# A change to a kernel

A Trainium2 kernel in raw Bass. Each change is traced through the code before it is run; then its result is given, and at the end why.

## The inputs

From the reference program:

~~~python
kernel_name = 'mk_adj_ffn_d4_adj_r2_64be09'
~~~

The reference program's inputs, by name, type and shape:

~~~text
x: float32 [128, 128, 128]
adj: float32 [128, 128, 128]
L0_gnn_W: float32 [128, 128]
L0_gnn_b: float32 [128]
L0_gnn_alpha: float32 []
L0_ffn_Wg: float32 [128, 8]
L0_ffn_bg: float32 [8]
L0_ffn_bias: float32 [8]
L0_ffn_W1: float32 [8, 128, 256]
L0_ffn_b1: float32 [8, 256]
L0_ffn_W2: float32 [8, 256, 128]
L0_ffn_b2: float32 [8, 128]
L1_gnn_W_rel: float32 [128, 128]
L1_gnn_b_rel: float32 [128]
L1_gnn_W_root: float32 [128, 128]
L1_gnn_ln_gamma: float32 [128]
L1_gnn_ln_beta: float32 [128]
L1_ffn_W1: float32 [128, 512]
L1_ffn_b1: float32 [512]
L1_ffn_Wg: float32 [512, 8]
L1_ffn_bg: float32 [8]
L1_ffn_Wd: float32 [8, 512, 128]
L1_ffn_bd: float32 [8, 128]
L2_gnn_gamma: float32 [128]
L2_gnn_beta: float32 [128]
L2_gnn_W_self: float32 [128, 128]
L2_gnn_W_neigh: float32 [128, 128]
L2_ffn_attention_mask: float32 [8, 1, 1, 2048]
L2_ffn_wr: float32 [128, 1]
L2_ffn_br: float32 [1]
L2_ffn_w1: float32 [128, 512]
L2_ffn_b1: float32 [512]
L2_ffn_w2: float32 [512, 128]
L2_ffn_b2: float32 [128]
L3_gnn_W1: float32 [5, 128, 256]
L3_gnn_b1: float32 [5, 256]
L3_gnn_W2: float32 [5, 256, 128]
L3_gnn_b2: float32 [5, 128]
L3_gnn_fusion_w: float32 [5]
L3_ffn_W_gat: float32 [128, 16]
L3_ffn_att_src: float32 [4, 4]
L3_ffn_att_dst: float32 [4, 4]
L3_ffn_b_gat: float32 [16]
L3_ffn_ln_gamma: float32 [16]
L3_ffn_ln_beta: float32 [16]
L3_ffn_W1: float32 [4, 128, 256]
L3_ffn_b1: float32 [4, 256]
L3_ffn_W2: float32 [4, 256, 128]
L3_ffn_b2: float32 [4, 128]
L3_ffn_edge_index: int32 [2, 524288]
~~~

## The kernel

This version passes the check below. Parts that the changes do not touch are left out, as marked.

~~~python
from contextlib import ExitStack
import concourse.bass as bass
import numpy as np
from concourse import mybir
F32, BF16 = mybir.dt.float32, mybir.dt.bfloat16
I32, U32 = mybir.dt.int32, mybir.dt.uint32
ALU, ACT, AX = mybir.AluOpType, mybir.ActivationFunctionType, mybir.AxisListType
P = 128
B, N, D = 128, 128, 128
NODES = B * N
EDGES = 524288
G = 4
NET_TURNS = B // G
NORMS = 10
HIDS, YS = 24, 16
# ... lines 16 to 25 left out
BIG, HUGE = 1e30, 3e38
# ... lines 27 to 48 stand in the diff
        ("L3_ffn_att_src", HE), ("L3_ffn_att_dst", HE), ("L3_ffn_b_gat", HE), ("L3_ffn_ln_gamma", HE),
# ... lines 50 to 61 left out
def build(nc, x_in, adj_in, adjT_in, edges, rows_in_dram, consts_in, expert_biases, mats, out):
# ... lines 63 to 69 stand in the diff
    carry_rows = nc.dram_tensor("carry_rows", (P, 2 * CARRY), F32).ap()
    with ExitStack() as ctx:
        def sb(name, shape, dt=F32, stack=ctx):
            return stack.enter_context(nc.sbuf_tensor(name, shape, dt))
        def bank(name, shape=(P, 512)):
            return ctx.enter_context(nc.psum_tensor(name, list(shape), F32))
        def sem(name):
            return ctx.enter_context(nc.semaphore(name))
        T = bank("T")
# ... lines 79 to 86 stand in the diff
        for name, n in CONSTS:
            const[name] = consts[:, at:at + n]
            at += n
        ident, iota, before, earlier, falling, cut_row = (
# ... lines 91 to 97 left out
        (wt0, wg0, w1_0, w2_0, w_rel, w_root, w1_1, wg1, wd_1, w_self, w_neigh, wr, w1_2, w2_2, w1_3, w2_3, w_gat,
         w1_4, w2_4, b1_0, b1_1, b1_2, b1_3, b1_4) = (mat[name] for name, _ in MATS)
        b2_0 = sb("b2_0", [G * 8, G * D])
# ... lines 101 to 108 stand in the diff
        eps = sb("eps", [P, 1])
        one = sb("one", [P, 1])
# ... lines 111 to 119 stand in the diff
        ZT, NBT, AGT = (sb(n, [P, G * N]) for n in ("ZT", "NBT", "AGT"))
# ... lines 121 to 140 left out
        bits = sb("bits", [P, CHUNK], I32)
        bitsf = bits[:, :].bitcast(F32)
        with ExitStack() as sorting:
            POS_t = sb("POS", [P, TILES], F32, sorting)
            VAL_t = sb("VAL", [P, TILES], F32, sorting)
# ... lines 146 to 163 stand in the diff
        owner_row = sb("owner_row", [P, ROW])
        end_place, end_part = sb("end_place", [P, P], I32), sb("end_part", [P, P], I32)
# ... lines 166 to 182 left out
        denominator = sb("denominator", [P, G, HEADS])
        agg = sb("agg", [P, G, HE])
        tail_gate = sb("tail_gate", [P, G, EXPERTS])
        scattered = [sem(f"scattered{i}") for i in range(4)]
        indices_loaded = [sem(f"indices_loaded{i}") for i in range(2)]
        gathered = [sem(f"gathered{i}") for i in range(2)]
        states_stored = [sem(f"states_stored{i}") for i in range(2)]
        vector_ticks, variance_ready, deviation_ready, vector_steps = (
            sem(n) for n in ("vector_ticks", "variance_ready", "deviation_ready", "vector_steps"))
        outputs_ready, outputs_used, adj_loaded, adj_rows_used = (
            sem(n) for n in ("outputs_ready", "outputs_used", "adj_loaded", "adj_rows_used"))
        degrees_ready, degree_roots_ready, x_loaded, results_stored = (
            sem(n) for n in ("degrees_ready", "degree_roots_ready", "x_loaded", "results_stored"))
# ... lines 196 to 213 left out
        pre_ready, softplus_steps, joint_mixed_ready, joint_mixed_copied = (
            sem(n) for n in ("pre_ready", "softplus_steps", "joint_mixed_ready", "joint_mixed_copied"))
        joint_hidden_ready, joint_hidden_done, joint_values_ready, joint_values_copied = (
            sem(n) for n in ("joint_hidden_ready", "joint_hidden_done", "joint_values_ready", "joint_values_copied"))
        joints_stacked, joints_ready, edges_loaded, loops_made = (
# ... lines 219 to 258 stand in the diff
            link(ins)
            eng.sem_inc(vector_ticks, 1)
# ... lines 261 to 278 left out
        def vector_network(eng, t, slot):
            count = [0]
            def link(ins):
                ins.then_inc(vector_steps, 1)
                count[0] += 1
                eng.wait_ge(vector_steps, t * NET_STEPS + count[0])
# ... lines 285 to 429 left out
            for k, name in enumerate(("L3_ffn_att_src", "L3_ffn_att_dst")):
# ... lines 431 to 434 left out
                    link(ins)
# ... lines 436 to 442 stand in the diff
            def evacuate(k, dst):
                eng.wait_ge(turned, t * 8 + k)
                eng.activation(dst[:, :], T[:, :], ACT.Copy).then_inc(turned_copied, 1)
            def hidden(n, func, bias):
                eng.wait_ge(hidden_ready, t * HIDS + n + 1)
                eng.activation(HT[:, n % 4, :], HP[n % 2][:, :], func, bias=bias).then_inc(hidden_done, 1)
            def gate_columns(k):
                eng.wait_ge(gates_turned, t * 2 + k)
                eng.activation(CT[:, :], T[0:G * 8, 0:P], ACT.Copy).then_inc(gate_columns_ready, 1)
            eng.wait_ge(degrees_ready, t + 1)
# ... lines 453 to 480 stand in the diff
            evacuate(6, NBT)
# ... lines 482 to 485 left out
            eng.wait_ge(softplus_steps, t * 2 + 1)
# ... lines 487 to 496 stand in the diff
            eng.wait_ge(joint_mixed_ready, t + 1)
            eng.activation(UT[:, :], T[:, 0:GROUPS * GJ], ACT.Copy).then_inc(joint_mixed_copied, 1)
# ... lines 499 to 509 left out
        def tensor_network(eng, t, slot):
# ... lines 511 to 517 left out
            def hidden(n, w, src):
                if n >= 2:
                    eng.wait_ge(hidden_done, t * HIDS + n - 1)
                eng.matmul(HP[n % 2][:, :], w, src[:, :], start=True, stop=True).then_inc(hidden_ready, 1)
# ... lines 522 to 645 left out
        def hold(eng, sem, value, ticks):
            eng.wait_ge(sem, value)
            eng.sem_inc(ticks, 1)
# ... lines 649 to 659 left out
        def sync_network(eng, t, more=True):
            if more:
                hold(eng, adj_rows_used, t + 1, sync_ticks)
                load_adj(eng, t + 1)
                hold(eng, x_used, t + 1, sync_ticks)
                load_x(eng, t + 1)
                hold(eng, mixed2_ready, t + 1, sync_ticks)
                load_adjT(eng, t + 1)
            hold(eng, joints_ready, t + 1, sync_ticks)
            for g in range(G):
                eng.dma_start(ZS[g * JOINTS:(g + 1) * JOINTS, :], Z[0:JOINTS, g, :]).then_inc(joints_stacked, 16)
            if more:
                hold(eng, joint_degrees_ready, t + 1, sync_ticks)
                load_blocks(eng, t + 1)
            hold(eng, fused_ready, t + 1, sync_ticks)
            for g in range(G):
                eng.dma_start(FB[:, g, :], F[g * JOINTS:(g + 1) * JOINTS, :]).then_inc(fused_back, 16)
            hold(eng, table_ready, t + 1, sync_ticks)
            eng.dma_start(table[bass.ds(t * G * N, G * N), :].rearrange("(g n) c -> n g c", g=G),
                          TAB[:, :, :]).then_inc(results_stored, 16)
# ... lines 680 to 686 stand in the diff
            link(eng.tensor_copy(VAL.bitcast(I32)[:, 0:LOOPS], loop_ids[:, :]))
            for c in range(0, TILES, CHUNK):
                cs = slice(c, c + CHUNK)
                link(eng.tensor_scalar(bits[:, :], POS.bitcast(I32)[:, cs], 7, None, ALU.logical_shift_right))
                link(eng.tensor_copy(high[:, cs], bits[:, :]))
                link(eng.tensor_scalar(bits[:, :], POS.bitcast(I32)[:, cs], 127, None, ALU.bitwise_and))
# ... lines 693 to 701 stand in the diff
        def vector_count(eng, t):
            for u in range(UNROLL):
                b = u % 2
                eng.wait_ge(pairs_counted, t * UNROLL + max(u - 1, 0) + FREE)
                onehot_of(eng, OH[:, b, :, :], digit, t * (4 * UNROLL) + 4 * u)
                onehot_of(eng, OH2[:, b, :, :], high, t * (4 * UNROLL) + 4 * u).then_inc(pairs_ready, 1)
        def tensor_count(eng, t):
            for u in range(UNROLL):
                b = u % 2
                eng.wait_ge(pairs_ready, t * UNROLL + u + 1)
                for k in range(4):
                    ins = eng.matmul(T[:, 0:P], OH[:, b, :, k], OH2[:, b, :, k], start=False, stop=False,
                                     skip_group_check=True)
                ins.then_inc(pairs_counted, 1)
        def vector_bases(eng, link):
# ... lines 717 to 821 stand in the diff
                link(eng.tensor_tensor(begun[:, :, :], first_place[:, :].unsqueeze(1).broadcast_to([P, OWN, P]), cuts,
# ... lines 823 to 902 left out
        def vector_scan_turn(eng, t, more=True):
            count = [0]
            def link(ins):
                ins.then_inc(scan_steps, 1)
                count[0] += 1
                eng.wait_ge(scan_steps, t * SCAN_STEPS + count[0] + 2)
# ... lines 909 to 919 left out
        def pool_gather(eng, t):
            for h in range(2):
                hold(eng, sources_ready, t * 2 + h + 1, pool_ticks)
                hold(eng, states_ready, t * 2 + h + FREE, pool_ticks)
                for j in range(SPAN):
                    eng.indirect_dma_start(rows_in[:, h, j * ROW:(j + 1) * ROW], None, table,
                                           bass.IndirectOffsetOnAxis(source[:, h, j:j + 1].bitcast(U32), 0),
                                           bounds_check=NODES - 1, oob_is_err=False).then_inc(gathered[h], 16)
        def load_indices(eng, t, h):
            eng.dma_start(indices[:, h, :], order_rows[:, bass.ds((t * 2 + h) * SPAN, SPAN)]).then_inc(indices_loaded[h], 16)
        def sync_scan(eng, t, more=True):
# ... lines 931 to 985 left out
            def link(ins):
                ins.then_inc(tail_steps, 1)
                count[0] += 1
                eng.wait_ge(tail_steps, t * TAIL_STEPS + count[0])
# ... lines 990 to 1080 left out
        def tensor_tail(eng, t):
            def hidden(n):
                if n >= 2:
                    eng.wait_ge(tail_hidden_done, t * 8 + n - 1 + FREE)
                eng.matmul(HP[n % 2][:, :], w1_4[:, n * D:(n + 1) * D], ZT[:, :], start=True, stop=True)\
                    .then_inc(tail_hidden_ready, 1)
# ... lines 1087 to 1114 left out
        def sync_tail(eng, t, more=True):
# ... lines 1116 to 1121 left out
            eng.dma_start(out[bass.ds(t * G, G)].rearrange("g n d -> n g d"), XIN[:, :, :]).then_inc(out_stored, 16)
        def pool_setup(eng):
# ... lines 1124 to 1131 stand in the diff
                .then_inc(edges_loaded, 16)
            eng.dma_start(VAL.bitcast(I32)[:, LOOPS:TILES], edges[0].rearrange("(p c) -> p c", p=P))\
# ... lines 1134 to 1137 left out
            for name, _ in MATS:
                eng.dma_start(mat[name][:, :], mats[name]).then_inc(weights_loaded, 16)
            eng.wait_ge(cleared, 1)
            for tile, bias, n in ((b2_0, 0, 8), (b2_1, 1, 8), (b2_4, 2, EXPERTS)):
                for g in range(G):
                    eng.dma_start(tile[g * n:(g + 1) * n, g * D:(g + 1) * D], expert_biases[bias])\
# ... lines 1144 to 1151 stand in the diff
            eng.memset(b2_0[:, :], 0.0)
# ... lines 1153 to 1161 stand in the diff
            eng.memset(eps[:, :], EPS)
# ... lines 1163 to 1169 stand in the diff
            eng.tensor_scalar(share[:, :], fusion, share_sum[:, 0:1], None, ALU.subtract).then_inc(fusion_shifted, 1)
# ... lines 1171 to 1175 left out
# ... lines 1176 to 1212 stand in the diff
                sync_scan(sp, t)
# ... lines 1214 to 1216 left out
            sp.wait_ge(carry_ready, 1)
            sp.dma_start(carry_rows, carry_out[:, :]).then_inc(carry_stored, 16)
# ... lines 1219 to 1221 left out
            sp.wait_ge(out_stored, NET_TURNS * 16 + FREE)
            sp.wait_ge(results_stored, NET_TURNS * 48 + FREE)
            for h in range(2):
                sp.wait_ge(states_stored[h], SCAN_TURNS * 16 + FREE)
            for done in scattered:
                sp.wait_ge(done, SCATTERS * 256)
# ... lines 1228 to 1238 stand in the diff
                                    bounds_check=NODES - 1, oob_is_err=False).then_inc(owner_row_loaded, 16)
            with pool.Fori(0, SCAN_TURNS) as t:
                pool_gather(pool, t)
            for h in range(2):
                pool.wait_ge(states_stored[h], SCAN_TURNS * 16 + FREE)
            pool.wait_ge(carry_stored, 16)
            with pool.Fori(0, NET_TURNS) as t:
                pool_tail(pool, t)
        @block.scalar
# ... lines 1248 to 1256 stand in the diff
            act.activation(chain[:, 0, :], chain[:, 0, :], ACT.Exp)
            act.activation(chain[:, 2, :], chain[:, 2, :], ACT.Exp).then_inc(chain_exps_ready, 1)
# ... lines 1259 to 1261 left out
        def _(dve):
            chain_count = [0]
            def link(ins):
                ins.then_inc(vector_links, 1)
                chain_count[0] += 1
                dve.wait_ge(vector_links, chain_count[0])
            def first_link(ins, n=[0]):
# ... lines 1269 to 1288 stand in the diff
            with dve.Fori(0, SCAN_TURNS - 1) as t:
# ... lines 1290 to 1295 left out
        def _(pe):
            pe.wait_ge(bf_consts_ready, 1)
# ... lines 1298 to 1300 left out
            pe.matmul(T[:, 0:P], zeros_b[:, :], zeros_b[:, :], start=False, stop=True,
# ... lines 1302 to 1309 stand in the diff
            with pe.Fori(0, NET_TURNS) as t:
                tensor_tail(pe, t)
def kernel(**inputs):
# ... lines 1313 to 1342 left out
    tables = {
        "ident": np.eye(P, dtype=np.float32), "iota": np.tile(np.arange(P, dtype=np.float32), (P, 1)),
        "before": lower.T, "earlier": lower, "falling": np.tile(np.arange(8, 0, -1, dtype=np.float32), (P, 1)),
# ... lines 1346 to 1363 left out
~~~

## The check

Each version is built for the chip and then run in the instruction-level simulator with its race detector on. The run must end, and the outputs must be finite and agree with the reference within bounds. A version can fail by a data race, a semaphore race, a deadlock, NaN or inf, wrong values, a read of memory that it has not written, or a refusal by the build. The simulator fills memory that was never written with NaN and refuses most reads of bytes that still belong to an earlier tile.

## Change 1, to the kernel above

~~~diff
--- before.py
+++ after.py
@@ -27,22 +27,20 @@
 LOOPS = NODES // P
 TILES = LOOPS + EDGES // P
 PLACES = TILES * P
-BLOCKS = TILES // P
 WIDTH = PLACES // P
 CHUNK = TILES // 4
 UNROLL = 4
 TURNS = TILES // (4 * UNROLL)
 SCATTERS = TILES // 32
-LOOP_BIT = 1 << 21
-EMPTY = 1 << 22
 FAR = 1 << 20
 SPAN = 64
 SCAN_TURNS = WIDTH // (2 * SPAN)
 OWN = 32
+TILES_FREE = 8
 FREE = 1
 SLOTS = 22
 RANK_NETS = TURNS // SLOTS
-NET_STEPS, RANK_STEPS, SCAN_STEPS, TAIL_STEPS = 95, 5, 30, 39
+NET_STEPS, RANK_STEPS, SCAN_STEPS, TAIL_STEPS = 95, 2, 30, 39
 ROWS = [("L0_gnn_b", D), ("L0_gnn_alpha", 1), ("L0_ffn_bg", 8), ("L0_ffn_bias", 8), ("L1_gnn_ln_gamma", D),
         ("L1_gnn_ln_beta", D), ("L1_gnn_b_rel", D), ("L1_ffn_bg", 8), ("L2_gnn_gamma", D), ("L2_gnn_beta", D),
         ("L2_ffn_br", 1), ("L2_ffn_b2", D), ("L3_gnn_b2", GROUPS * D), ("L3_gnn_fusion_w", GROUPS),
@@ -63,7 +61,6 @@
     table = nc.dram_tensor("table", (NODES, ROW), F32).ap()
     x_mid = nc.dram_tensor("x_mid", (NET_TURNS, P, G * D), F32).ap()
     zT_mid = nc.dram_tensor("zT_mid", (NET_TURNS, P, G * D), F32).ap()
-    by_low = nc.dram_tensor("by_low", (PLACES, 1), F32).ap()
     order = nc.dram_tensor("order", (PLACES, 1), I32).ap()
     order_rows = order.rearrange("(p c) o -> p (c o)", p=P)
     state_rows = nc.dram_tensor("state_rows", (P, WIDTH * ROW), F32).ap()
@@ -79,8 +76,8 @@
         HP = [bank(f"HP{i}") for i in range(2)]
         Y = [bank(f"Y{i}", (P, 4, D)) for i in range(2)]
         T4 = T[:, :].rearrange("p (g d) -> p g d", g=4)
-        RP = [bank(f"RP{i}") for i in range(2)]
-        RT = bank("RT", (P, 4, P))
+        KEYS, LOOK, counter = bank("KEYS"), bank("LOOK"), bank("counter")
+        NEXT, TURNED = counter[:, 0:P], counter[:, P:3 * P].bitcast(BF16)
         consts = sb("consts", [P, CONST_TOTAL])
         at = 0
         const = {}
@@ -101,8 +98,7 @@
         b2_1 = sb("b2_1", [G * 8, G * D])
         b2_4 = sb("b2_4", [G * EXPERTS, G * D])
         wr_wide = sb("wr_wide", [P, P])
-        before_b = sb("before_b", [P, P], BF16)
-        ones_b = sb("ones_b", [P, P], BF16)
+        ident_b, ident128_b = sb("ident_b", [P, P], BF16), sb("ident128_b", [P, P], BF16)
         zeros_b = sb("zeros_b", [P, P], BF16)
         ones = sb("ones", [P, P])
         zeros = sb("zeros", [P, P])
@@ -111,9 +107,9 @@
         gate_bias0 = sb("gate_bias0", [P, 8])
         share = sb("share", [P, GROUPS])
         share_sum = sb("share_sum", [P, 1])
-        count, countT = sb("count", [P, P]), sb("countT", [P, P])
+        count = sb("count", [P, P])
         totals = sb("totals", [P, P])
-        base_low, base_high = sb("base_low", [P, P]), sb("base_high", [P, P])
+        base_high = sb("base_high", [P, P])
         first_place, last_place = sb("first_place", [P, P]), sb("last_place", [P, P])
         XIN, A, AT, X, Z, H, XS, NB, R, W, SP = (
             sb(n, [P, G, D]) for n in ("XIN", "A", "AT", "X", "Z", "H", "XS", "NB", "R", "W", "SP"))
@@ -146,18 +142,17 @@
             POS, VAL = POS_t[:, :], VAL_t[:, :]
             digit = sb("digit", [P, TILES], BF16, sorting)
             high = sb("high", [P, TILES], BF16, sorting)
-            bits2 = sb("bits2", [P, CHUNK], I32, sorting)
             loop_ids = sb("loop_ids", [P, LOOPS], I32, sorting)
             OH = sb("OH", [P, 2, P, 4], BF16, sorting)
             OH2 = sb("OH2", [P, 2, P, 4], BF16, sorting)
             iota4 = sb("iota4", [P, P, 4], BF16, sorting)
-            picked = sb("picked", [P, 4, P], F32, sorting)
-            places = sb("places", [P, 4, P], F32, sorting)
-            run = sb("run", [P, 2, P], F32, sorting)
-            place16 = sb("place16", [P, 16], F32, sorting)
-            skip16 = sb("skip16", [P, 16], F32, sorting)
+            OHT = sb("OHT", [P, 4 * P], F32, sorting)
+            picked = sb("picked", [P, 8, P], F32, sorting)
+            next_place = sb("next_place", [P, 2, P], F32, sorting)
+            place16, equal16, skip16, key16 = (sb(n, [P, 16], F32, sorting)
+                                               for n in ("place16", "equal16", "skip16", "key16"))
             stage_place = sb("stage_place", [P, 2, 16], I32, sorting)
-            stage_value = sb("stage_value", [P, 2, 16], F32, sorting)
+            stage_value = sb("stage_value", [P, 2, 16], I32, sorting)
         begun = sb("begun", [P, OWN, P], BF16)
         begun_sum = sb("begun_sum", [P, P])
         owner = sb("owner", [P, 1], I32)
@@ -219,40 +214,39 @@
             sem(n) for n in ("joints_stacked", "joints_ready", "edges_loaded", "loops_made"))
         pairs_counted, pairs_ready, counts_ready, count_copied = (
             sem(n) for n in ("pairs_counted", "pairs_ready", "counts_ready", "count_copied"))
-        sums_ready, count_turned, count_turn_copied, rank_steps = (
-            sem(n) for n in ("sums_ready", "count_turned", "count_turn_copied", "rank_steps"))
-        onehots_ready, prefixes_ready, totals_ready, ranks_taken = (
-            sem(n) for n in ("onehots_ready", "prefixes_ready", "totals_ready", "ranks_taken"))
-        places_ready, staged, blocks_turned_copied, sorted_loaded = (
-            sem(n) for n in ("places_ready", "staged", "blocks_turned_copied", "sorted_loaded"))
-        blocks_turned, begun_ready, owner_ready, owner_written = (
-            sem(n) for n in ("blocks_turned", "begun_ready", "owner_ready", "owner_written"))
-        ends_ready, owner_row_loaded, states_ready, sources_ready = (
-            sem(n) for n in ("ends_ready", "owner_row_loaded", "states_ready", "sources_ready"))
-        exponents_ready, exps_ready, scan_steps, chain_in_ready = (
-            sem(n) for n in ("exponents_ready", "exps_ready", "scan_steps", "chain_in_ready"))
-        chain_turned, chain_exponents_ready, chain_exps_ready, chain_ready = (
-            sem(n) for n in ("chain_turned", "chain_exponents_ready", "chain_exps_ready", "chain_ready"))
-        chain_back, carry_ready, node_rows_used, tail_staged = (
-            sem(n) for n in ("chain_back", "carry_ready", "node_rows_used", "tail_staged"))
-        node_rows_loaded, tail_steps, node_exponents_ready, node_exps_ready = (
-            sem(n) for n in ("node_rows_loaded", "tail_steps", "node_exponents_ready", "node_exps_ready"))
-        agg_variance_ready, agg_deviation_ready, tail_gap_ready, tail_gap_exp_ready = (
-            sem(n) for n in ("agg_variance_ready", "agg_deviation_ready", "tail_gap_ready", "tail_gap_exp_ready"))
-        tail_gate_ready, tail_x_loaded, tail_outputs_ready, tail_outputs_used = (
-            sem(n) for n in ("tail_gate_ready", "tail_x_loaded", "tail_outputs_ready", "tail_outputs_used"))
-        tail_bias_ready, out_stored, out_ready, tail_hidden_ready = (
-            sem(n) for n in ("tail_bias_ready", "out_stored", "out_ready", "tail_hidden_ready"))
-        tail_hidden_done, tail_gates_turned, tail_gate_columns_ready, tail_z_loaded = (
-            sem(n) for n in ("tail_hidden_done", "tail_gates_turned", "tail_gate_columns_ready", "tail_z_loaded"))
-        free, consts_loaded, weights_loaded, cleared = (
-            sem(n) for n in ("free", "consts_loaded", "weights_loaded", "cleared"))
+        sums_ready, places_begun, rank_steps, tile_counted = (
+            sem(n) for n in ("sums_ready", "places_begun", "rank_steps", "tile_counted"))
+        ranks_taken, onehots_ready, keys_ready, equals_taken = (
+            sem(n) for n in ("ranks_taken", "onehots_ready", "keys_ready", "equals_taken"))
+        lookups_ready, places_ready, next_copied, onehots_turned = (
+            sem(n) for n in ("lookups_ready", "places_ready", "next_copied", "onehots_turned"))
+        turned_onehots_copied, staged, begun_ready, owner_ready = (
+            sem(n) for n in ("turned_onehots_copied", "staged", "begun_ready", "owner_ready"))
+        owner_written, ends_ready, owner_row_loaded, states_ready = (
+            sem(n) for n in ("owner_written", "ends_ready", "owner_row_loaded", "states_ready"))
+        sources_ready, exponents_ready, exps_ready, scan_steps = (
+            sem(n) for n in ("sources_ready", "exponents_ready", "exps_ready", "scan_steps"))
+        chain_in_ready, chain_turned, chain_exponents_ready, chain_exps_ready = (
+            sem(n) for n in ("chain_in_ready", "chain_turned", "chain_exponents_ready", "chain_exps_ready"))
+        chain_ready, chain_back, carry_ready, node_rows_used = (
+            sem(n) for n in ("chain_ready", "chain_back", "carry_ready", "node_rows_used"))
+        tail_staged, node_rows_loaded, tail_steps, node_exponents_ready = (
+            sem(n) for n in ("tail_staged", "node_rows_loaded", "tail_steps", "node_exponents_ready"))
+        node_exps_ready, agg_variance_ready, agg_deviation_ready, tail_gap_ready = (
+            sem(n) for n in ("node_exps_ready", "agg_variance_ready", "agg_deviation_ready", "tail_gap_ready"))
+        tail_gap_exp_ready, tail_gate_ready, tail_x_loaded, tail_outputs_ready = (
+            sem(n) for n in ("tail_gap_exp_ready", "tail_gate_ready", "tail_x_loaded", "tail_outputs_ready"))
+        tail_outputs_used, tail_bias_ready, out_stored, out_ready = (
+            sem(n) for n in ("tail_outputs_used", "tail_bias_ready", "out_stored", "out_ready"))
+        tail_hidden_ready, tail_hidden_done, tail_gates_turned, tail_gate_columns_ready = (
+            sem(n) for n in ("tail_hidden_ready", "tail_hidden_done", "tail_gates_turned", "tail_gate_columns_ready"))
+        tail_z_loaded, consts_loaded, weights_loaded, cleared = (
+            sem(n) for n in ("tail_z_loaded", "consts_loaded", "weights_loaded", "cleared"))
         places_blanked, bf_consts_ready, fusion_shifted, fusion_exp_ready = (
             sem(n) for n in ("places_blanked", "bf_consts_ready", "fusion_shifted", "fusion_exp_ready"))
-        weights_ready0, carry_stored, done, vector_links = (
-            sem(n) for n in ("weights_ready0", "carry_stored", "done", "vector_links"))
-        sync_ticks, pool_ticks = (
-            sem(n) for n in ("sync_ticks", "pool_ticks"))
+        weights_ready0, carry_stored, vector_links, sync_ticks = (
+            sem(n) for n in ("weights_ready0", "carry_stored", "vector_links", "sync_ticks"))
+        pool_ticks = sem("pool_ticks")
         def vector_norms(eng, t, src, dst, k, link, last_signal=None):
             for g in range(G):
                 ins = eng.bn_stats(stats[:, g, :], src[:, g, :])
@@ -436,7 +430,7 @@
                 else:
                     ins.then_inc(table_ready, 1)
             assert count[0] == NET_STEPS, count[0]
-        def scalar_network(eng, t):
+        def scalar_network(eng, t, slot):
             def root(k):
                 eng.wait_ge(variance_ready, t * NORMS + k)
                 eng.activation(deviation[:, :], moments[:, :, 1], ACT.Sqrt, bias=eps[:, 0:1]).then_inc(deviation_ready, 1)
@@ -453,28 +447,42 @@
             eng.activation(degree_root[:, :], degree[:, :], ACT.Sqrt).then_inc(degree_roots_ready, 1)
             root(1)
             evacuate(1, ZT)
+            slot()
             root(2)
             evacuate(2, ZT)
-            for n in range(4):
+            for n in range(2):
+                hidden(n, ACT.Relu, b1_0[:, n:n + 1])
+            slot()
+            for n in range(2, 4):
                 hidden(n, ACT.Relu, b1_0[:, n:n + 1])
             eng.wait_ge(gate_gap_ready, t + 1)
             eng.activation(gap_exp[:, :], top[:, 1, :], ACT.Exp).then_inc(gate_exp_ready, 1)
-            for n in range(4, 16):
-                eng.wait_ge(outputs_ready, t * YS + n // 2 - 1)
-                hidden(n, ACT.Relu, b1_0[:, n:n + 1])
+            slot()
+            for e in range(1, 8):
+                if e < 7:
+                    for n in (2 * e + 2, 2 * e + 3):
+                        eng.wait_ge(outputs_ready, t * YS + n // 2 - 1)
+                        hidden(n, ACT.Relu, b1_0[:, n:n + 1])
+                slot()
             gate_columns(1)
             root(3)
             root(4)
             evacuate(3, ZT)
             eng.wait_ge(mixed1_ready, t + 1)
             eng.activation(AGT[:, :], Y[0][:, :, :].rearrange("p g n -> p (g n)"), ACT.Copy).then_inc(mixed1_copied, 1)
+            slot()
             root(5)
             evacuate(4, ZT)
             for n in range(4):
                 hidden(16 + n, ACT.Gelu, b1_1[:, n:n + 1])
+            slot()
             eng.wait_ge(shifted_ready, t + 1)
             eng.activation(probs[:, :, :], logits[:, :, :], ACT.Exp).then_inc(probs_ready, 1)
+            slot()
+            slot()
             gate_columns(2)
+            for e in range(2, 8):
+                slot()
             root(6)
             root(7)
             evacuate(5, ZT)
@@ -487,10 +495,12 @@
             eng.activation(soft, soft, ACT.Exp, scale=-1.0).then_inc(softplus_steps, 1)
             eng.wait_ge(softplus_steps, t * 2 + 2)
             eng.activation(soft, soft, ACT.Ln, bias=one[:, 0:1]).then_inc(softplus_ready, 1)
+            slot()
             root(8)
             evacuate(7, ZT)
             for n in range(4):
                 hidden(20 + n, ACT.Gelu_apprx_tanh, b1_2[:, n:n + 1])
+            slot()
             root(9)
             eng.wait_ge(joint_degrees_ready, t + 1)
             eng.activation(root5[:, :], deg5[:, :], ACT.Sqrt).then_inc(joint_roots_ready, 1)
@@ -680,7 +690,7 @@
             eng.dma_start(x_mid[bass.ds(t, 1)].rearrange("t p c -> p (t c)"),
                           X[:, :, :].rearrange("p g d -> p (g d)")).then_inc(results_stored, 16)
             eng.dma_start(zT_mid[bass.ds(t, 1)].rearrange("t p c -> p (t c)"), ZT[:, :]).then_inc(results_stored, 16)
-        def vector_prepare_low(eng, link):
+        def vector_prepare(eng, link):
             eng.wait_ge(edges_loaded, 32)
             eng.wait_ge(loops_made, 1)
             link(eng.tensor_copy(POS.bitcast(I32)[:, 0:LOOPS], loop_ids[:, :]))
@@ -693,9 +703,9 @@
                 link(eng.tensor_copy(digit[:, cs], bits[:, :]))
                 link(eng.tensor_scalar(bitsf, high[:, cs], 127.5, 128.0, ALU.is_gt, ALU.mult))
                 link(eng.tensor_tensor(digit[:, cs], digit[:, cs], bitsf, ALU.add))
-                link(eng.tensor_scalar(bitsf, VAL.bitcast(I32)[:, cs], float(NODES - 1), None, ALU.min))
-                link(eng.scalar_tensor_tensor(VAL[:, cs], high[:, cs], float(NODES), bitsf, ALU.mult, ALU.add))
-            link(eng.tensor_scalar(VAL[:, 0:LOOPS], VAL[:, 0:LOOPS], float(LOOP_BIT), None, ALU.add))
+            link(eng.tensor_scalar(VAL.bitcast(I32)[:, :], VAL.bitcast(I32)[:, :], NODES - 1, None, ALU.min))
+            link(eng.tensor_scalar(VAL.bitcast(I32)[:, :], VAL.bitcast(I32)[:, :], NODES - 1, None, ALU.bitwise_and))
+            link(eng.tensor_scalar(VAL.bitcast(I32)[:, 0:LOOPS], VAL.bitcast(I32)[:, 0:LOOPS], NODES, None, ALU.add))
         def onehot_of(eng, out, digits, column):
             return eng.tensor_tensor(out, iota4[:, :, :], digits[:, bass.ds(column, 4)].unsqueeze(1).broadcast_to([P, P, 4]),
                                      ALU.is_equal)
@@ -717,105 +727,103 @@
             eng.wait_ge(counts_ready, 1)
             eng.tensor_copy(count[:, :], T[:, 0:P]).then_inc(count_copied, 1)
             eng.wait_ge(sums_ready, 1)
-            for bank, base in ((Y[0], base_low), (Y[1], base_high)):
-                total = bank[:, 0, :]
-                link(eng.tensor_copy(totals[:, :], total))
-                link(eng.tensor_tensor_scan(base[:, :], totals[:, :], zeros[:, :], 0.0, ALU.add, ALU.add))
-                link(eng.tensor_tensor(base[:, :], base[:, :], totals[:, :], ALU.subtract))
+            link(eng.tensor_copy(totals[:, :], Y[1][:, 0, :]))
+            link(eng.tensor_tensor_scan(base_high[:, :], totals[:, :], zeros[:, :], 0.0, ALU.add, ALU.add))
+            link(eng.tensor_tensor(base_high[:, :], base_high[:, :], totals[:, :], ALU.subtract))
             link(eng.tensor_tensor(first_place[:, :], Y[0][:, 1, :], base_high[:, :], ALU.add))
             link(eng.tensor_tensor(last_place[:, :], first_place[:, :], count[:, :], ALU.add))
             link(eng.tensor_scalar(last_place[:, :], last_place[:, :], -1.0, None, ALU.add))
+            eng.tensor_copy(next_place[:, 0, :], first_place[:, :]).then_inc(places_begun, 1)
+            eng.wait_ge(places_begun, 1)
         def tensor_bases(eng):
             eng.wait_ge(count_copied, 1)
-            eng.transpose(T[:, 0:P], count[:, :], ident[:, :]).then_inc(count_turned, 1)
-            eng.wait_ge(count_turn_copied, 1)
-            eng.matmul(Y[0][:, 0, :], ones[:, :], countT[:, :], start=True, stop=True)
             eng.matmul(Y[1][:, 0, :], ones[:, :], count[:, :], start=True, stop=True)
             eng.matmul(Y[0][:, 1, :], before[:, :], count[:, :], start=True, stop=True).then_inc(sums_ready, 1)
-        def vector_rank(eng, t, s):
+            eng.wait_ge(places_begun, 1)
+            eng.matmul(NEXT[:, :], ident[:, :], first_place[:, :], start=True, stop=False, skip_group_check=True)
+        def vector_rank(eng, t):
             q = t * UNROLL
+            here = bass.ds(t * (4 * UNROLL), 4 * UNROLL)
             steps = [0]
             def link(ins):
                 ins.then_inc(rank_steps, 1)
                 steps[0] += 1
                 eng.wait_ge(rank_steps, t * RANK_STEPS + steps[0])
             def build(u):
-                onehot_of(eng, OH[:, u % 2, :, :], digit, (t - s * TURNS) * (4 * UNROLL) + 4 * u)\
-                    .then_inc(onehots_ready, 1)
+                eng.wait_ge(tile_counted, 4 * (q + u) + (TILES_FREE - 4))
+                if u >= 2:
+                    eng.wait_ge(ranks_taken, q + (u - 1 + FREE))
+                onehot_of(eng, OH[:, u % 2, :, :], digit, t * (4 * UNROLL) + 4 * u)
+                onehot_of(eng, OH2[:, u % 2, :, :], high, t * (4 * UNROLL) + 4 * u).then_inc(onehots_ready, 1)
             build(0)
+            eng.tensor_scalar(skip16[:, :], digit[:, here], 127.5, float(FAR), ALU.is_gt, ALU.mult)
+            link(eng.scalar_tensor_tensor(key16[:, :], high[:, here], float(P), digit[:, here], ALU.mult, ALU.add))
             for u in range(UNROLL):
                 if u + 1 < UNROLL:
                     build(u + 1)
-                eng.wait_ge(prefixes_ready, q + u + 1)
-                link(eng.tensor_tensor(places[:, :, :], RP[u % 2][:, :].rearrange("p (k d) -> p k d", k=4),
-                                       run[:, u % 2, :].unsqueeze(1).broadcast_to([P, 4, P]), ALU.add))
+                eng.wait_ge(keys_ready, q + u + 1)
                 for k in range(4):
-                    eng.tensor_tensor_reduce(picked[:, k, :], places[:, k, :], OH[:, u % 2, :, k], 1.0, 0.0, ALU.mult,
-                                             ALU.add, place16[:, 4 * u + k:4 * u + k + 1])
-                eng.wait_ge(totals_ready, q + u + 1)
-                eng.tensor_tensor(run[:, (u + 1) % 2, :], run[:, u % 2, :], RT[:, u % 2, :], ALU.add)\
-                    .then_inc(ranks_taken, 1)
-                eng.wait_ge(ranks_taken, q + u + 1)
-            here = bass.ds((t - s * TURNS) * (4 * UNROLL), 4 * UNROLL)
-            link(eng.tensor_scalar(skip16[:, :], digit[:, here], 127.5, float(FAR), ALU.is_gt, ALU.mult))
+                    ins = eng.scalar_tensor_tensor(picked[:, k, :], KEYS[:, k * P:(k + 1) * P],
+                                                   key16[:, 4 * u + k:4 * u + k + 1], earlier[:, :], ALU.is_equal,
+                                                   ALU.mult, accum_out=equal16[:, 4 * u + k:4 * u + k + 1])
+                ins.then_inc(equals_taken, 1)
+                eng.wait_ge(lookups_ready, q + u + 1)
+                for k in range(4):
+                    ins = eng.tensor_tensor_reduce(picked[:, 4 + k, :], LOOK[:, k * P:(k + 1) * P], OH2[:, u % 2, :, k], 1.0,
+                                                   0.0, ALU.mult, ALU.add, place16[:, 4 * u + k:4 * u + k + 1])
+                ins.then_inc(ranks_taken, 1)
+            eng.wait_ge(ranks_taken, q + (UNROLL + FREE))
+            link(eng.tensor_tensor(place16[:, :], place16[:, :], equal16[:, :], ALU.add))
             eng.tensor_tensor(POS.bitcast(I32)[:, here], place16[:, :], skip16[:, :], ALU.add).then_inc(places_ready, 1)
             assert steps[0] == RANK_STEPS, steps[0]
         def tensor_rank(eng, t):
             q = t * UNROLL
             for u in range(UNROLL):
                 b = u % 2
-                prefix, total = RP[b], RT[:, b, :]
                 eng.wait_ge(onehots_ready, q + u + 1)
-                if u >= 2:
-                    eng.wait_ge(ranks_taken, q + u - 1)
-                eng.matmul(prefix[:, :].rearrange("p (k d) -> p k d", k=4), before_b[:, :],
-                           OH[:, b, :, :].rearrange("p d k -> p k d"), start=True, stop=False)
-                for k in range(3):
-                    later = OH[:, b, :, k].unsqueeze(1).broadcast_to([P, 3 - k, P])
-                    ins = eng.matmul(prefix[:, (k + 1) * P:].rearrange("p (k d) -> p k d", d=P), ones_b[:, :], later,
-                                     start=False, stop=(k == 2))
-                ins.then_inc(prefixes_ready, 1)
-                if u >= 1:
-                    eng.wait_ge(ranks_taken, q + u)
+                eng.wait_ge(next_copied, 4 * (q + u) + FREE)
                 for k in range(4):
-                    ins = eng.matmul(total, ones_b[:, :], OH[:, b, :, k], start=(k == 0), stop=(k == 3))
-                ins.then_inc(totals_ready, 1)
-        def pool_scatter(eng, t, s, target, dt):
+                    ins = eng.transpose(TURNED[:, k * P:(k + 1) * P], OH[:, b, :, k], ident_b[:, :])
+                ins.then_inc(onehots_turned, 1)
+                eng.wait_ge(equals_taken, q + u + FREE)
+                for k in range(4):
+                    column = bass.ds(t * (4 * UNROLL) + (4 * u + k), 1)
+                    eng.matmul(KEYS[:, k * P:(k + 1) * P], digit[:, column].broadcast_to([P, P]), ident_b[:, :],
+                               start=True, stop=False)
+                    ins = eng.matmul(KEYS[:, k * P:(k + 1) * P], high[:, column].broadcast_to([P, P]), ident128_b[:, :],
+                                     start=False, stop=True)
+                ins.then_inc(keys_ready, 1)
+                eng.wait_ge(turned_onehots_copied, q + u + 1)
+                eng.wait_ge(ranks_taken, q + u + FREE)
+                for k in range(4):
+                    eng.wait_ge(next_copied, 4 * (q + u) + (k + FREE))
+                    ins = eng.matmul(LOOK[:, k * P:(k + 1) * P], OHT[:, k * P:(k + 1) * P], next_place[:, k % 2, :],
+                                     start=True, stop=True)
+                    if k == 3:
+                        ins.then_inc(lookups_ready, 1)
+                    eng.matmul(NEXT[:, :], OH[:, b, :, k], OH2[:, b, :, k], start=False, stop=False,
+                               skip_group_check=True).then_inc(tile_counted, 1)
+        def scalar_rank(eng, t):
+            q = t * UNROLL
+            for u in range(UNROLL):
+                eng.wait_ge(onehots_turned, q + u + 1)
+                eng.activation(OHT[:, :], TURNED[:, :], ACT.Copy).then_inc(turned_onehots_copied, 1)
+                for k in range(4):
+                    eng.wait_ge(tile_counted, 4 * (q + u) + (k + 1 + TILES_FREE))
+                    eng.activation(next_place[:, (k + 1) % 2, :], NEXT[:, :], ACT.Copy).then_inc(next_copied, 1)
+        def pool_scatter(eng, t):
             for half in range(2):
                 here = bass.ds(t * 32 + 16 * half, 16)
-                hold(eng, places_ready, t * 2 + half + 1 + s * TURNS, pool_ticks)
+                hold(eng, places_ready, t * 2 + half + 1, pool_ticks)
                 if not (isinstance(t, int) and t == 0):
-                    hold(eng, scattered[2 * s + half], t * 256, pool_ticks)
+                    hold(eng, scattered[half], t * 256, pool_ticks)
                 eng.tensor_copy(stage_place[:, half, :], POS.bitcast(I32)[:, here])
-                eng.tensor_copy(stage_value[:, half, :].bitcast(I32), VAL.bitcast(I32)[:, here]).then_inc(staged, 1)
-                hold(eng, staged, t * 2 + half + 1 + s * TURNS, pool_ticks)
+                eng.tensor_copy(stage_value[:, half, :], VAL.bitcast(I32)[:, here]).then_inc(staged, 1)
+                hold(eng, staged, t * 2 + half + 1, pool_ticks)
                 for j in range(16):
-                    eng.indirect_dma_start(target, bass.IndirectOffsetOnAxis(stage_place[:, half, j:j + 1].bitcast(U32), 0),
-                                           stage_value[:, half, j:j + 1].bitcast(dt), None,
-                                           bounds_check=PLACES - 1, oob_is_err=False)\
-                        .then_inc(scattered[2 * s + half], 16)
-        def vector_prepare_high(eng, link):
-            eng.wait_ge(blocks_turned_copied, BLOCKS)
-            for c in range(0, TILES, CHUNK):
-                cs = slice(c, c + CHUNK)
-                link(eng.tensor_copy(bits[:, :], VAL[:, cs]))
-                link(eng.tensor_scalar(bits2[:, :], bits[:, :], 14, 127, ALU.logical_shift_right, ALU.bitwise_and))
-                link(eng.tensor_copy(digit[:, cs], bits2[:, :]))
-                link(eng.tensor_scalar(high[:, cs], VAL[:, cs], EMPTY - 0.5, 128.0, ALU.is_gt, ALU.mult))
-                link(eng.tensor_tensor(digit[:, cs], digit[:, cs], high[:, cs], ALU.add))
-                link(eng.tensor_scalar(bits[:, :], bits[:, :], NODES - 1, None, ALU.bitwise_and))
-                link(eng.tensor_scalar(VAL[:, cs], VAL[:, cs], LOOP_BIT - 0.5, float(NODES), ALU.is_gt, ALU.mult))
-                link(eng.tensor_tensor(VAL.bitcast(I32)[:, cs], VAL[:, cs], bits[:, :], ALU.add))
-        def tensor_turn_blocks(eng):
-            eng.wait_ge(sorted_loaded, 16)
-            for c in range(BLOCKS):
-                if c >= 2:
-                    eng.wait_ge(blocks_turned_copied, c - 1)
-                eng.transpose(RP[c % 2][:, 0:P], POS[:, c * P:(c + 1) * P], ident[:, :]).then_inc(blocks_turned, 1)
-        def scalar_turn_blocks(eng):
-            for c in range(BLOCKS):
-                eng.wait_ge(blocks_turned, c + 1)
-                eng.activation(VAL[:, c * P:(c + 1) * P], RP[c % 2][:, 0:P], ACT.Copy).then_inc(blocks_turned_copied, 1)
+                    eng.indirect_dma_start(order, bass.IndirectOffsetOnAxis(stage_place[:, half, j:j + 1].bitcast(U32), 0),
+                                           stage_value[:, half, j:j + 1], None,
+                                           bounds_check=PLACES - 1, oob_is_err=False).then_inc(scattered[half], 16)
         def vector_owner(eng, link):
             for c in range(0, P, OWN):
                 cuts = cut_row[:, c:c + OWN].unsqueeze(2).broadcast_to([P, OWN, P])
@@ -1124,8 +1132,10 @@
             eng.iota(loop_ids[:, :], [[P, LOOPS]], base=0, channel_multiplier=1).then_inc(loops_made, 1)
         def sync_setup(eng):
             for free in (pairs_counted, results_stored, states_ready, *states_stored, node_rows_used,
-                         tail_outputs_used, tail_hidden_done, out_stored, out_ready):
+                         tail_outputs_used, tail_hidden_done, out_stored, out_ready, next_copied, equals_taken,
+                         ranks_taken):
                 eng.sem_inc(free, FREE)
+            eng.sem_inc(tile_counted, TILES_FREE)
             eng.dma_start(consts[:, :], consts_in).then_inc(consts_loaded, 16)
             eng.dma_start(row_tile[:, :], rows_in_dram.partition_broadcast(P)).then_inc(consts_loaded, 16)
             eng.dma_start(POS.bitcast(I32)[:, LOOPS:TILES], edges[1].rearrange("(p c) -> p c", p=P))\
@@ -1144,8 +1154,6 @@
                         .then_inc(weights_loaded, 16)
             load_blocks(eng, 0)
             for c in range(4):
-                eng.dma_start(by_low.rearrange("(p c) o -> p (c o)", p=P)[:, c * CHUNK:(c + 1) * CHUNK],
-                              bits2[:, :].bitcast(F32)).then_inc(places_blanked, 16)
                 eng.dma_start(order_rows[:, c * CHUNK:(c + 1) * CHUNK], high[:, 0:2 * CHUNK].bitcast(I32))\
                     .then_inc(places_blanked, 16)
         def vector_setup(eng, link):
@@ -1153,9 +1161,7 @@
             eng.memset(b2_1[:, :], 0.0)
             eng.memset(b2_4[:, :], 0.0)
             eng.memset(ABIN[:, :], 0.0)
-            eng.memset(high[:, :], 0.0)
-            eng.memset(bits2[:, :].bitcast(F32), float(EMPTY)).then_inc(cleared, 1)
-            eng.memset(ones_b[:, :], 1.0)
+            eng.memset(high[:, :], 0.0).then_inc(cleared, 1)
             eng.memset(zeros_b[:, :], 0.0)
             eng.memset(ones[:, :], 1.0)
             eng.memset(zeros[:, :], 0.0)
@@ -1163,7 +1169,8 @@
             link(eng.memset(one[:, :], 1.0))
             eng.wait_ge(consts_loaded, 32)
             link(eng.tensor_copy(iota4[:, :, :], iota[:, :].unsqueeze(2).broadcast_to([P, P, 4])))
-            eng.tensor_copy(before_b[:, :], before).then_inc(bf_consts_ready, 1)
+            eng.tensor_copy(ident_b[:, :], ident)
+            eng.tensor_scalar(ident128_b[:, :], ident, float(P), None, ALU.mult).then_inc(bf_consts_ready, 1)
             link(eng.tensor_tensor(gate_bias0[:, :], row("L0_ffn_bg"), row("L0_ffn_bias"), ALU.add))
             fusion = row("L3_gnn_fusion_w")
             link(eng.tensor_reduce(share_sum[:, :], fusion, AX.X, ALU.max))
@@ -1176,37 +1183,25 @@
             eng.wait_ge(weights_loaded, 16 * (len(MATS) + 3 * G))
             eng.tensor_copy(wr_wide[:, :], wr[:, 0:1].broadcast_to([P, P])).then_inc(weights_ready0, 1)
         block = ctx.enter_context(nc.Block())
-        HALF = NET_TURNS // 2
-        PASS2 = NET_TURNS // 2
-        def over_network(eng, body, before_second):
+        def over_network(eng, body, rank):
+            def slots_of(t):
+                taken = [0]
+                def slot():
+                    if taken[0] < SLOTS:
+                        rank(t * SLOTS + taken[0])
+                        taken[0] += 1
+                return slot
             with eng.Fori(0, RANK_NETS) as t:
-                body(t, 0)
-            with eng.Fori(RANK_NETS, PASS2) as t:
-                body(t, None)
-            before_second()
-            with eng.Fori(PASS2, PASS2 + RANK_NETS) as t:
-                body(t, 1)
-            with eng.Fori(PASS2 + RANK_NETS, NET_TURNS - 1) as t:
-                body(t, None)
-            body(NET_TURNS - 1, None)
-        def slots_of(t, s, rank):
-            taken = [0]
-            def slot():
-                if s is not None and taken[0] < SLOTS:
-                    rank((t - s * PASS2) * SLOTS + (taken[0] + s * TURNS))
-                    taken[0] += 1
-            return slot
+                body(t, slots_of(t))
+            with eng.Fori(RANK_NETS, NET_TURNS - 1) as t:
+                body(t, lambda: None)
+            body(NET_TURNS - 1, lambda: None)
         @block.sync
         def _(sp):
-            def load_sorted():
-                for half in range(2):
-                    sp.wait_ge(scattered[half], SCATTERS * 256)
-                sp.dma_start(POS.rearrange("p (c j) -> p c j", j=P),
-                             by_low.rearrange("(c p j) o -> p c (j o)", p=P, j=P)).then_inc(sorted_loaded, 16)
             sync_setup(sp)
-            over_network(sp, lambda t, s: sync_network(sp, t, more=not isinstance(t, int)), load_sorted)
+            over_network(sp, lambda t, slot: sync_network(sp, t, more=not isinstance(t, int)), None)
             for half in range(2):
-                sp.wait_ge(scattered[2 + half], SCATTERS * 256)
+                sp.wait_ge(scattered[half], SCATTERS * 256)
             load_indices(sp, 0, 0)
             load_indices(sp, 0, 1)
             with sp.Fori(0, SCAN_TURNS - 1) as t:
@@ -1228,11 +1223,10 @@
         @block.gpsimd
         def _(pool):
             pool_setup(pool)
-            pool.wait_ge(places_blanked, 128)
-            for s, (target, dt) in enumerate(((by_low, F32), (order, I32))):
-                pool_scatter(pool, 0, s, target, dt)
-                with pool.Fori(1, SCATTERS) as t:
-                    pool_scatter(pool, t, s, target, dt)
+            pool.wait_ge(places_blanked, 64)
+            pool_scatter(pool, 0)
+            with pool.Fori(1, SCATTERS) as t:
+                pool_scatter(pool, t)
             pool.wait_ge(owner_written, 1)
             pool.wait_ge(results_stored, NET_TURNS * 48 + FREE)
             pool.indirect_dma_start(owner_row[:, :], None, table, bass.IndirectOffsetOnAxis(owner[:, :].bitcast(U32), 0),
@@ -1248,9 +1242,7 @@
         def _(act):
             act.wait_ge(fusion_shifted, 1)
             act.activation(share[:, :], share[:, :], ACT.Exp).then_inc(fusion_exp_ready, 1)
-            act.wait_ge(count_turned, 1)
-            act.activation(countT[:, :], T[:, 0:P], ACT.Copy).then_inc(count_turn_copied, 1)
-            over_network(act, lambda t, s: scalar_network(act, t), lambda: scalar_turn_blocks(act))
+            over_network(act, lambda t, slot: scalar_network(act, t, slot), lambda n: scalar_rank(act, n))
             with act.Fori(0, SCAN_TURNS) as t:
                 scalar_scan(act, t)
             act.wait_ge(chain_exponents_ready, 1)
@@ -1269,20 +1261,15 @@
                 ins.then_inc(scan_steps, 1)
                 n[0] += 1
                 dve.wait_ge(scan_steps, n[0])
-            def prepare_second():
-                vector_prepare_high(dve, link)
-                link(dve.tensor_copy(run[:, 0, :], base_high[:, :]))
             vector_setup(dve, link)
-            dve.wait_ge(places_blanked, 128)
-            vector_prepare_low(dve, link)
+            dve.wait_ge(places_blanked, 64)
+            vector_prepare(dve, link)
             with dve.Fori(0, TURNS) as t:
                 vector_count(dve, t)
             vector_bases(dve, link)
-            link(dve.tensor_copy(run[:, 0, :], base_low[:, :]))
-            over_network(dve, lambda t, s: vector_network(dve, t, slots_of(t, s, lambda n: vector_rank(dve, n, s))),
-                         prepare_second)
+            over_network(dve, lambda t, slot: vector_network(dve, t, slot), lambda n: vector_rank(dve, n))
             for half in range(2):
-                dve.wait_ge(scattered[2 + half], SCATTERS * 256)
+                dve.wait_ge(scattered[half], SCATTERS * 256)
             vector_owner(dve, link)
             vector_scan_start(dve, link)
             vector_sources(dve, 0, 0, first_link)
@@ -1302,8 +1289,8 @@
                       skip_group_check=True).then_inc(counts_ready, 1)
             tensor_bases(pe)
             pe.wait_ge(weights_ready0, 1)
-            over_network(pe, lambda t, s: tensor_network(pe, t, slots_of(t, s, lambda n: tensor_rank(pe, n))),
-                         lambda: tensor_turn_blocks(pe))
+            over_network(pe, lambda t, slot: tensor_network(pe, t, slot), lambda n: tensor_rank(pe, n))
+            pe.matmul(NEXT[:, :], zeros_b[:, :], zeros_b[:, :], start=False, stop=True, skip_group_check=True)
             pe.wait_ge(begun_ready, 1)
             pe.matmul(T[:, 0:1], begun_sum[:, :], ones[:, 0:1], start=True, stop=True).then_inc(owner_ready, 1)
             tensor_chain(pe)
~~~

### Trace

1. The diff, hunk by hunk.
- Constants: `BLOCKS`, `LOOP_BIT` and `EMPTY` go, `TILES_FREE = 8` comes, and `RANK_STEPS` goes from 5 to 2.
- DRAM: `by_low` goes. PSUM: `RP`, `RT` become `KEYS`, `LOOK`, `counter`, with `NEXT` and `TURNED` as views of `counter`.
- SBUF: `ident_b`, `ident128_b`, `OHT`, `next_place`, `equal16`, `key16` come; `before_b`, `ones_b`, `countT`, `base_low`, `bits2`, `places`, `run` go.
- Semaphores: the turn, prefix and block ones go; `tile_counted`, `keys_ready`, `equals_taken`, `lookups_ready`, `next_copied`, `onehots_turned`, `turned_onehots_copied`, `places_begun` come.
- `scalar_network` takes `slot`.
- Vector preparation, bases and ranking, tensor ranking, a new `scalar_rank`, and `pool_scatter` change to one sort pass using `scattered[half]`.
- Setup increments, blanking waits (128 to 64), `over_network` and the engine bodies change.

2. Sizes. `EDGES // P` is 4096, so `TILES` is 4224, `TURNS` 264 and `RANK_NETS` 12. `SCATTERS` is 132, at two halves per trip, so 264 `places_ready` values, which match. The banks are `T`, two `HP`, two `Y`, `KEYS`, `LOOK`, `counter`: eight. `TURNED` is 256 fp32 columns seen as 512 bf16, four blocks of 128. SBUF gains `OHT` and a larger `picked` but loses `bits2`, `places` and `run`, so growth is small.

3. Slots. The printed scalar slots are three before the expert loop, seven in it, four up to `gate_columns(2)`, six in `range(2, 8)`, then two more: 22, equal to `SLOTS`. The vector and tensor slot positions lie in left-out lines, so their interleaving cannot be compared here.

4. Could the first ranking tile stall? `build(0)` waits for `tile_counted` 4, given by sync's 8; `build(1)` waits for 8, also given. PE waits for `onehots_ready` 1, `next_copied` 1 (sync), transposes, then `equals_taken` 1 (sync), writes `KEYS`, waits for `turned_onehots_copied` 1 and `ranks_taken` 1 (sync). LOOK k=0 and NEXT k=0 take `tile_counted` to 9. ACT waits for 9, copies, and `next_copied` becomes 2, which is the wait of k=1. After k=3 the count is 12 and `next_copied` is 5, the value tile 1 wants. The chain moves.

5. A middle trip, t=5, u=2: q is 20. `build(2)` waits for `tile_counted` 92, that is 84 real matmuls, so tiles 0 to 20 have stopped reading `OH`, and for `ranks_taken` 22, so 21 lookups have stopped reading `OH2`. That covers buffer 0's previous user, tile 20. On the last trip, t=263, u=3, q is 1052. The final wait, `q + (UNROLL + FREE)`, is 1057, and 1056 tiles plus sync's 1 make it. `link` is called twice, equal to `RANK_STEPS`.

6. Is a bank read by one engine while another writes it? `KEYS` is rewritten behind `equals_taken`, `LOOK` behind `ranks_taken`. In `counter`, transposes wait for all earlier `next_copied`, ACT reads `TURNED` behind `onehots_turned`, and the first NEXT matmul waits for `turned_onehots_copied`. Later ones wait for the previous NEXT copy. `next_place[(k+1)%2]` is written after `tile_counted` k+1, which follows the lookup that last read that half. The accesses are ordered.

7. Does the running count survive in `counter`? NEXT is seeded with `start=True, stop=False` and then added to with `start=False`, while `eng.transpose(TURNED[...], OH..., ident_b)` writes the same 2 KiB bank on all four quadrants. The Trainium skill's PSUM page says a transpose of 2-byte elements clears the written-bits of its whole bank, as a first matmul does, whatever its flag. NEXT keeps its data but loses its bits. The next `start=False` matmul at k=0 therefore overwrites the base places with the tile's own counts. In tile 0, k=0 still looks up the vector copy in `next_place[:, 0, :]`, but k=1 looks up bare counts. Places are wrong from there on: a finding of finite wrong values, since `order` is blanked to zeros beforehand and its entries stay legal indices.

8. New operands. `KEYS` gets digit plus 128 times high, from a broadcast stationary column against identities, so every row holds the tile's keys; `earlier` masks them and `accum_out` sums. Each vector instruction has one PSUM input. `ident_b` and `ident128_b` are written before `bf_consts_ready`, which PE waits for. `first_place` is waited for by `places_begun`. These are supplied.

9. Preparation. `VAL` is clamped, masked and has `NODES` added for loop columns, all in int32 and each behind `link`. Blanking issues four DMAs at 16, 64 in total, equal to both waits of 64. No one waits for the removed `blocks_turned_copied` or `sorted_loaded` in printed lines.

10. The removed second pass and its waits. The old scatter incremented `scattered[2 * s + half]`, so four semaphores were in use. The new one has only `.then_inc(scattered[half], 16)` and `for half in range(2)`, so indices 0 and 1. Vector and sync wait on `scattered[half]` at the owner and index-load points, 132 × 256 = 33792, which 132 × 16 × 16 delivers. But `scattered = [sem(f"scattered{i}") for i in range(4)]` is outside every hunk. So is the end of the sync body: `for done in scattered:` followed by `sp.wait_ge(done, SCATTERS * 256)`.

11. Running that loop: `scattered0` and `scattered1` reach 33792 and pass. `scattered2` stays at 0 because no printed instruction increments it any longer; `sync_setup` gives increments to other names only. The wait for 33792 is never met, and `scattered3` would be the same. The sync engine sits there for ever on every schedule.

12. Weighing. The ranking fault of step 7 gives finite wrong numbers, but outputs are compared only after the run ends. The wait of step 11 does not depend on data and keeps the run from ending. No race or refusal was found ahead of it in the printed lines. Duplicate places from step 7 could in principle make scatters collide in `order`, which is only possible, while the hang is certain. The forecast is a hang of the sync engine at its final waits.

Verdict before the run: it deadlocks (chance of passing: 3 in 100).

### Result

The version failed with a data race.

~~~text
RaceCondition: Single-core race (core 0)
WRITE(order) without proper synchronization with prior op WRITE(order) that updates scattered0 to 16, but this WRITE only waited on scattered0 >= 0. Both are SDMA packets (numbered per (queue, engine) ring, over the whole run, in the order their producers registered them): prior is packet #0 on SWDGE queue 0 (qPoolDynamic) engine 0; current is packets on SWDGE queue 0 (qPoolDynamic) engines 0,1,2,3,4,5,6,7,8,9,10,11,12,13,14,15 (#1 on engine 0): one is a single packet on engine 0 and the other is sprayed over several engines, of which that one is not known to move, alone, the bytes both touch, [cut]
Prior Instruction I-407 :  PL DMACopy out=[dt.int32@order_set:[[1, 540672], [1, 1]]] in=[dt.int32@stage_value_set:[[32, 128], [1, 1]], dt.uint32@stage_place_set:[[32, 128], [1, 1]], R[Pool_val_540671_405]] queue=qPoolDynamic mode=Copy oob_is_err=False cce_op=AluOpType.bypass single_packet=False ant_dge_precooked=False  update:S[scattered0]+=16
Current Instruction I-410 :  PL DMACopy out=[dt.int32@order_set:[[1, 540672], [1, 1]]] in=[dt.int32@stage_value_set+1:[[32, 128], [1, 1]], dt.uint32@stage_place_set+1:[[32, 128], [1, 1]], R[Pool_val_540671_408]] queue=qPoolDynamic mode=Copy oob_is_err=False cce_op=AluOpType.bypass single_packet=False ant_dge_precooked=False  update:S[scattered0]+=16
~~~

## Trying a fix

Step 7 found this; step 12 named the colliding scatters. Column 1 looks up bare counts, so I-410's 128 places are all 0, where I-407's packet #0 wrote. The message's address part is cut. `TURNED` needs a bank other than `NEXT`'s; step 11's unsignalled semaphores must go too.

~~~diff
--- before.py
+++ after.py
@@ -78,5 +78,5 @@
         T4 = T[:, :].rearrange("p (g d) -> p g d", g=4)
         KEYS, LOOK, counter = bank("KEYS"), bank("LOOK"), bank("counter")
-        NEXT, TURNED = counter[:, 0:P], counter[:, P:3 * P].bitcast(BF16)
+        NEXT, TURNED = counter[:, 0:P], LOOK[:, 0:2 * P].bitcast(BF16)
         consts = sb("consts", [P, CONST_TOTAL])
         at = 0
@@ -179,5 +179,5 @@
         agg = sb("agg", [P, G, HE])
         tail_gate = sb("tail_gate", [P, G, EXPERTS])
-        scattered = [sem(f"scattered{i}") for i in range(4)]
+        scattered = [sem(f"scattered{i}") for i in range(2)]
         indices_loaded = [sem(f"indices_loaded{i}") for i in range(2)]
         gathered = [sem(f"gathered{i}") for i in range(2)]
@@ -783,4 +783,5 @@
                 eng.wait_ge(onehots_ready, q + u + 1)
                 eng.wait_ge(next_copied, 4 * (q + u) + FREE)
+                eng.wait_ge(ranks_taken, q + u + FREE)
                 for k in range(4):
                     ins = eng.transpose(TURNED[:, k * P:(k + 1) * P], OH[:, b, :, k], ident_b[:, :])
@@ -795,5 +796,4 @@
                 ins.then_inc(keys_ready, 1)
                 eng.wait_ge(turned_onehots_copied, q + u + 1)
-                eng.wait_ge(ranks_taken, q + u + FREE)
                 for k in range(4):
                     eng.wait_ge(next_copied, 4 * (q + u) + (k + FREE))
~~~

`NEXT` keeps its written-bits because only its own matmuls now write `counter`. `TURNED` borrows `LOOK`: the earlier `ranks_taken` wait protects the previous tile's lookups, and `turned_onehots_copied` still precedes the new ones. That wait needs only earlier tiles, so it closes no cycle. Two `scattered` semaphores both reach 33792, so the final loop ends. No space is added. Slot order in left-out lines remains the main risk. Chance of passing: 85 in 100.

The patched version passed the check.

The run confirms that the patch cures the fault; the patched version was not run on a chip. The `range(2)` edit was not run alone. More order than needed came in: the `KEYS` matmuls now wait for `ranks_taken` too, so they can no longer overlap the previous tile's lookup reductions. Issuing them before that wait would keep this. The earlier `next_copied` wait is now redundant, since the same wait stands again at k=0, ahead of the first write to `NEXT`.

## Why change 1 failed

The deciding rule is the one on the Trainium skill's PSUM page: a transpose of 1- or 2-byte elements clears, as a first matmul does, the written-bits of its whole bank on the 32-partition quadrants that it writes, here all four. While a running sum is still being added to, nothing of the kind may write its bank on its quadrants.

Before the change the running places lay in `run`, in SBUF, out of reach of those bits. `pool_scatter` already put no wait between its sixteen DMAs; distinct places kept them disjoint. A chip would also rank wrongly (not run).

The trace in hindsight. Step 7 found the cause but stopped at "finite wrong values". Step 12 misjudged it: "Duplicate places from step 7 could in principle make scatters collide in `order`, which is only possible". The first two columns were never worked out. `loop_ids` gives column 0 nodes 0 to 127 (high 0) and column 1 nodes 128 to 255 (high 1). Column 1 looks up high 1 in counts that hold only high 0, so the collision at place 0 is certain. Step 12's "No race or refusal was found" is therefore wrong.

Steps 10 and 11 stand: in the failing version nothing increments `scattered2`, so the final sync wait could not be met. No run showed that hang, because the race comes long before it; the forecast and the verdict named the later failure. In the patched version `range(2)` leaves only semaphores that the scatters increment.

The other counts (264, 12, 22, 92, 1057) recount correctly. Step 2's "so growth is small" is a harmless slip: by the printed sizes the removed SBUF tensors outweigh the new ones, so SBUF use shrinks.

To carry over. When a running PSUM sum shares a bank and quadrants with 1- or 2-byte transposes or with another group's `start=True` matmul, follow the cleared bits into the next `start=False` matmul. If the sum gives scatter addresses, compute those of scatters that have no wait between them, here the first two columns: an address that two of them share is a race, and it can end the run before a later hang.
